# A change to a kernel

A Trainium2 kernel in raw Bass. Each change is traced through the code before it is run; then its result is given, and at the end why.

## The inputs

The reference program's inputs, by name, type and shape:

~~~text
x: float32 [64, 128, 128]
adj: int32 [64, 128, 128]
nodemask: float32 [64, 128]
L0_gnn_W_fwd: float32 [128, 128]
L0_gnn_W_bwd: float32 [128, 128]
L0_gnn_W_loop: float32 [128, 128]
L0_gnn_Wg_fwd: float32 [128, 128]
L0_gnn_Wg_bwd: float32 [128, 128]
L0_gnn_Wg_loop: float32 [128, 128]
L0_gnn_b_fwd: float32 [39, 128]
L0_gnn_b_bwd: float32 [39, 128]
L0_gnn_b_loop: float32 [1, 128]
L0_gnn_bg_fwd: float32 [39, 128]
L0_gnn_bg_bwd: float32 [39, 128]
L0_gnn_bg_loop: float32 [1, 128]
~~~

## The kernel

This version passes the check below.

~~~python
from contextlib import ExitStack
import numpy as np
import concourse.bass as bass
from concourse import mybir
F32 = mybir.dt.float32
F32R = mybir.dt.float32r
BF16 = mybir.dt.bfloat16
I32 = mybir.dt.int32
U32 = mybir.dt.uint32
ALU = mybir.AluOpType
ACT = mybir.ActivationFunctionType
AX = mybir.AxisListType
B = 64
N = 128
D = 128
R = 39
FIRST_REL = 2
EPS = 1e-5
HALF = 64
GB = 4
GROUPS = B // GB
RING = 4
ROUNDS = GROUPS // RING
WARM_UP = 12
WARM_STEP = 3
ACT_NORM = 3
ACT_NORM_END = (4, 4, 2, 1)
SPLIT = 1
STORE_LAG = 7
def gnn_resnorm_kernel(nc, x, adj, w_fwd, w_bwd, w_loop, wg_fwd, wg_bwd, wg_loop,
                       b_fwd, b_bwd, b_loop, bg_fwd, bg_bwd, bg_loop, out):
    x_g = x.rearrange("(g b) n d -> g n b d", b=GB)
    adj_g = adj.rearrange("(g b) n m -> g n b m", b=GB)
    out_g = out.rearrange("(g b) n d -> g n b d", b=GB)
    ctx = ExitStack()
    with ctx:
        def sb(name, shape, dt):
            return ctx.enter_context(nc.sbuf_tensor(name, shape, dt))
        def sem(name):
            return ctx.enter_context(nc.semaphore(name))
        def ring_sem(name):
            return [sem(f"{name}{k}") for k in range(RING)]
        ident = sb("ident", [128, 128], F32)
        shares = sb("shares", [128, 128], F32R)
        minus_half = sb("minus_half", [128, 2, GB], F32)
        w_nat = sb("w_nat", [128, 3, D], F32)
        wg_nat = sb("wg_nat", [128, 3, D], F32)
        wgT = sb("wgT", [128, 3, D], F32)
        wcat_hi = sb("wcat_hi", [128, 2, D], F32R)
        wcat_lo = sb("wcat_lo", [128, 2, D], F32R)
        bias_f = sb("bias_f", [128, 2, D], F32)
        bias_rows = sb("bias_rows", [128, 1, 2 * D], F32R)
        warm = sb("warm", [128, 1], F32)
        x_sb = sb("x_sb", [128, RING, GB, D], F32)
        adj_sb = sb("adj_sb", [128, RING, GB, N], I32)
        mask = sb("mask", [128, RING, GB, N], F32R)
        xT_hi = sb("xT_hi", [128, RING, GB * N], F32R)
        xT_lo = sb("xT_lo", [128, RING, GB * N], F32R)
        gate = sb("gate", [128, 2, GB, D], F32)
        vals = sb("vals", [128, RING, GB, D], F32)
        vals_hi = sb("vals_hi", [128, RING, SPLIT, D], F32R)
        vals_lo = sb("vals_lo", [128, RING, SPLIT, D], F32R)
        y = sb("y", [128, RING, GB, D], F32)
        o_sb = sb("o_sb", [128, RING, GB, D], F32)
        stats = sb("stats", [128, RING, GB, 3], F32)
        var_eps = sb("var_eps", [128, RING, GB], F32)
        neg_mean = sb("neg_mean", [128, RING, GB], F32)
        rstd = sb("rstd", [128, RING, GB], F32)
        shift = sb("shift", [128, RING, GB], F32)
        excess = sb("excess", [128, RING, GB, N], BF16)
        row_excess = sb("row_excess", [128, GROUPS], F32)
        row_max = sb("row_max", [128, 1], F32)
        all_max = sb("all_max", [1, 1], F32)
        general = sb("general", [1, 1], I32)
        wcat = sb("wcat", [128, 2, 3, D], F32)
        rel_b = sb("rel_b", [128, R, 2, D], F32)
        rel_bg = sb("rel_bg", [128, R, 2, D], F32)
        rel_id = sb("rel_id", [128, R], F32)
        gx = sb("gx", [128, D], F32)
        gadj = sb("gadj", [128, N], I32)
        gadj_pair = sb("gadj_pair", [128, 2, N], F32)
        gxT = sb("gxT", [128, N], F32)
        gh = sb("gh", [128, 2, 3, D], F32)
        gh_b = sb("gh_b", [128, 2, D], F32)
        gg_b = sb("gg_b", [128, 2, D], F32)
        ggate = sb("ggate", [128, 2, D], F32)
        gvals = sb("gvals", [128, 2, D], F32)
        gmask = sb("gmask", [128, 2, N], F32)
        gy = sb("gy", [128, D], F32)
        gbn = sb("gbn", [128, 6], F32)
        gmv = sb("gmv", [128, 2], F32)
        gve = sb("gve", [128, 1], F32)
        grstd = sb("grstd", [128, 1], F32)
        go = sb("go", [128, D], F32)
        xT_ps = [ctx.enter_context(nc.psum_tensor(f"xT_ps{i}", [128, 512], F32)) for i in range(2)]
        hg_ps = [ctx.enter_context(nc.psum_tensor(f"hg_ps{i}", [128, GB, 2, D], F32)) for i in range(2)]
        sum_ps = [ctx.enter_context(nc.psum_tensor(f"sum_ps{i}", [128, GB, D], F32)) for i in range(2)]
        weights_in = sem("weights_in")
        bias_in = sem("bias_in")
        ident_cleared = sem("ident_cleared")
        ident_ready = sem("ident_ready")
        const_ready = sem("const_ready")
        wT_done = sem("wT_done")
        wT_copied = sem("wT_copied")
        wprod_done = sem("wprod_done")
        wcat_step = sem("wcat_step")
        bias_step = sem("bias_step")
        x_in = ring_sem("x_in")
        adj_in = ring_sem("adj_in")
        mask_ready = ring_sem("mask_ready")
        adj_tested = ring_sem("adj_tested")
        xT_done = ring_sem("xT_done")
        hi_ready = ring_sem("hi_ready")
        lo_ready = ring_sem("lo_ready")
        hg_done = ring_sem("hg_done")
        gate_ready = ring_sem("gate_ready")
        vals_ready = ring_sem("vals_ready")
        vals_hi_ready = sem("vals_hi_ready")
        vals_split = ring_sem("vals_split")
        sums_done = ring_sem("sums_done")
        y_ready = ring_sem("y_ready")
        stats_ready = ring_sem("stats_ready")
        moments_ready = sem("moments_ready")
        rstd_ready = sem("rstd_ready")
        shift_ready = sem("shift_ready")
        o_ready_act = ring_sem("o_ready_act")
        o_ready_dve = ring_sem("o_ready_dve")
        stored = ring_sem("stored")
        half_projected = sem("half_projected")
        half_gated = sem("half_gated")
        half_valued = sem("half_valued")
        half_summed = sem("half_summed")
        waits_apart = sem("waits_apart")
        row_max_ready = sem("row_max_ready")
        row_max_T = sem("row_max_T")
        all_max_ready = sem("all_max_ready")
        general_ready = sem("general_ready")
        g_weights_in = sem("g_weights_in")
        g_rel_in = sem("g_rel_in")
        g_rel_id = sem("g_rel_id")
        g_wT_done = sem("g_wT_done")
        g_wT_copied = sem("g_wT_copied")
        g_wprod_done = sem("g_wprod_done")
        g_wcat_ready = sem("g_wcat_ready")
        g_in = sem("g_in")
        g_adj_f = sem("g_adj_f")
        g_T_done = sem("g_T_done")
        g_T_ready = sem("g_T_ready")
        g_h_done = sem("g_h_done")
        g_h_copied = sem("g_h_copied")
        g_loop_biased = sem("g_loop_biased")
        g_loop_h_biased = sem("g_loop_h_biased")
        g_loop_gate = sem("g_loop_gate")
        g_loop_vals = sem("g_loop_vals")
        g_loop_sum = sem("g_loop_sum")
        g_biased = sem("g_biased")
        g_h_biased = sem("g_h_biased")
        g_gate = sem("g_gate")
        g_vals = sem("g_vals")
        g_rel_sum = sem("g_rel_sum")
        g_stat = sem("g_stat")
        g_rstd = sem("g_rstd")
        g_o = sem("g_o")
        g_stored = sem("g_stored")
        def run_slots(eng, slot, lag, peeled=1):
            for s in range(peeled * RING):
                slot(s // RING, s % RING)
            with eng.Fori(peeled, ROUNDS) as rnd:
                for k in range(RING):
                    slot(rnd, k)
            for s in range(lag):
                slot(ROUNDS + s // RING, s % RING)
        def at(rnd, k, back):
            q = (k - back) // RING
            if isinstance(rnd, int) and not 0 <= rnd + q < ROUNDS:
                return None
            return (k - back) % RING, (rnd + q if q else rnd)
        def wait(eng, sems, group, unit=1):
            if group is not None:
                k, rnd = group
                eng.wait_ge(sems[k], (rnd + 1) * unit)
        def wait_apart(eng, one, value):
            eng.wait_ge(one, value)
            eng.sem_inc(waits_apart, 1)
        def parts(group):
            last = isinstance(group[1], int) and group == (RING - 1, ROUNDS - 1)
            return (range(0, GB // 2), range(GB // 2, GB)) if last else (range(GB),)
        def span(graphs):
            return slice(graphs[0], graphs[-1] + 1)
        def wait_part(eng, sems, half, group, graphs):
            if graphs[-1] < GB - 1:
                eng.wait_ge(half, 1)
            else:
                wait(eng, sems, group)
        def part_sem(sems, half, group, graphs):
            return half if graphs[-1] < GB - 1 else sems[group[0]]
        def sums_of(group, graphs):
            if 0 < graphs[0] and len(parts(group)) > 1:
                return xT_ps[0][:, graphs[0] * D:(graphs[-1] + 1) * D].rearrange("p (b d) -> p b d", d=D)
            return sum_ps[group[0] % 2][:, span(graphs), :]
        def act_norm(group):
            k, rnd = group
            return ACT_NORM_END[k] if isinstance(rnd, int) and rnd == ROUNDS - 1 else ACT_NORM
        def batch(group):
            k, rnd = group
            if isinstance(rnd, int) and rnd == ROUNDS - 1 and k >= RING - 2:
                return slice(k, k + 1)
            return slice(k - 1, k + 1) if k % 2 else None
        def batches(group):
            k, rnd = group
            last = isinstance(rnd, int) and (k, rnd) == (RING - 1, ROUNDS - 1)
            return rnd * (RING // 2) + k // 2 + 1 + last
        def o_free(eng, group):
            k, rnd = group
            eng.wait_ge(stored[k], 16 * (rnd + 1))
        def wait_all_stored(eng):
            for k in range(RING):
                eng.wait_ge(stored[k], 16 * (ROUNDS + 1))
        block = ctx.enter_context(nc.Block())
        @block.sync
        def _(sp):
            sp.dma_start(w_nat[:, 0, :], w_loop).then_inc(weights_in, 16)
            sp.dma_start(wg_nat[:, 0, :], wg_loop).then_inc(weights_in, 16)
            def slot(rnd, k):
                here = at(rnd, k, 0)
                if here is not None:
                    group = rnd * RING + k
                    if at(rnd, k, RING) is not None:
                        wait_apart(sp, adj_tested[k], rnd)
                        wait_apart(sp, mask_ready[k], rnd)
                        sp.dma_start(adj_sb[:, k, :, :], adj_g[group]).then_inc(adj_in[k], 16)
                        wait_apart(sp, y_ready[k], rnd)
                    if at(rnd, k, 1) is not None:
                        sp.dma_start(x_sb[:, k, :, :], x_g[group]).then_inc(x_in[k], 16)
                    if at(rnd, k, RING) is None:
                        for j in {0: (), 1: (0, 1)}.get(k, (k,)):
                            sp.dma_start(adj_sb[:, j, :, :], adj_g[j]).then_inc(adj_in[j], 16)
                back = at(rnd, k, STORE_LAG)
                if back is not None:
                    j = back[0]
                    wait_apart(sp, o_ready_act[j], back[1] + 1)
                    if act_norm(back) < GB:
                        wait_apart(sp, o_ready_dve[j], back[1] + 1)
                    sp.dma_start(out_g[back[1] * RING + j], o_sb[:, j, :, :]).then_inc(stored[j], 16)
            for k in range(RING):
                sp.sem_inc(stored[k], 16)
            run_slots(sp, slot, STORE_LAG, peeled=2)
            wait_all_stored(sp)
            sp.wait_ge(general_ready, 1)
            with sp.If(sp.value_load(general[0:1, 0:1]) != 0):
                for i, w in ((1, w_fwd), (2, w_bwd)):
                    sp.dma_start(w_nat[:, i, :], w).then_inc(g_weights_in, 16)
                for i, w in ((1, wg_fwd), (2, wg_bwd)):
                    sp.dma_start(wg_nat[:, i, :], w).then_inc(g_weights_in, 16)
                for i, (b, bg) in enumerate(((b_fwd, bg_fwd), (b_bwd, bg_bwd))):
                    sp.dma_start(rel_b[:, :, i, :], b.partition_broadcast(128)).then_inc(g_rel_in, 16)
                    sp.dma_start(rel_bg[:, :, i, :], bg.partition_broadcast(128)).then_inc(g_rel_in, 16)
                with sp.Fori(0, B) as b:
                    sp.dma_start(gx[:, :], x[b]).then_inc(g_in, 16)
                    sp.dma_start(gadj[:, :], adj[b]).then_inc(g_in, 16)
                    sp.wait_ge(g_o, b + 1)
                    sp.dma_start(out[b], go[:, :]).then_inc(g_stored, 16)
                    wait_apart(sp, g_stored, 16 * (b + 1))
        @block.gpsimd
        def _(pool):
            pool.memset(ident[:, :], 0.0).then_inc(ident_cleared, 1)
            pool.memset(shares[:, :].bitcast(F32), 1.0 / HALF).then_inc(const_ready, 1)
            pool.memset(minus_half[:, :, :], -0.5).then_inc(const_ready, 1)
            pool.wait_ge(ident_cleared, 1)
            pool.affine_select(out=ident[:, :], in_=ident[:, :], compare_op=ALU.not_equal, fill=1.0,
                               base=0, pattern=[[-1, 128]], channel_multiplier=1).then_inc(ident_ready, 1)
            pool.wait_ge(bias_in, 32)
            pool.tensor_scalar(bias_rows[:, 0, :], bias_f[:, :, :].rearrange("p a d -> p (a d)"),
                               1.0, 0.0, ALU.mult, ALU.add).then_inc(bias_step, 1)
            pool.wait_ge(bias_step, 1)
            pool.tensor_tensor(bias_rows[HALF:128, 0, :], bias_f[HALF:128, :, :].rearrange("p a d -> p (a d)"),
                               bias_rows[HALF:128, 0, :].bitcast(F32), ALU.subtract).then_inc(bias_step, 1)
            pool.wait_ge(bias_step, 2)
            pool.wait_ge(const_ready, 2)
            def make_mask(group):
                k, rnd = group
                wait(pool, sums_done, at(rnd, k, RING))
                wait_apart(pool, adj_in[k], 16 * (rnd + 1))
                pool.tensor_scalar(mask[:, k, :, :], adj_sb[:, k, :, :], 1.0, 0.0, ALU.mult, ALU.add)\
                    .then_inc(mask_ready[k], 1)
            def split_vals(group):
                k, rnd = group
                wait(pool, sums_done, at(rnd, k, RING))
                wait_apart(pool, vals_ready[k], rnd + 1)
                pool.tensor_scalar(vals_hi[:, k, :, :], vals[:, k, GB - SPLIT:, :], 1.0, 0.0, ALU.mult, ALU.add)\
                    .then_inc(vals_hi_ready, 1)
                pool.wait_ge(vals_hi_ready, rnd * RING + k + 1)
                pool.tensor_tensor(vals_lo[:, k, :, :], vals[:, k, GB - SPLIT:, :], vals_hi[:, k, :, :].bitcast(F32),
                                   ALU.subtract).then_inc(vals_split[k], 1)
            def make_rstd(group):
                ks = batch(group)
                pool.wait_ge(moments_ready, batches(group))
                pool.tensor_tensor(rstd[:, ks, :], var_eps[:, ks, :], minus_half[:, 0:ks.stop - ks.start, :], ALU.pow)\
                    .then_inc(rstd_ready, 1)
                pool.wait_ge(rstd_ready, batches(group))
                pool.tensor_tensor(shift[:, ks, :], neg_mean[:, ks, :], rstd[:, ks, :], ALU.mult)\
                    .then_inc(shift_ready, 1)
            def slot(rnd, k):
                here, split, measured = at(rnd, k, 0), at(rnd, k, 2), at(rnd, k, 3)
                if here is not None and True:
                    make_mask(here)
                if split is not None and len(parts(split)) == 1:
                    split_vals(split)
                if here is not None and not True:
                    make_mask(here)
                if measured is not None and batch(measured) is not None:
                    make_rstd(measured)
            run_slots(pool, slot, 3)
            wait_all_stored(pool)
            pool.wait_ge(general_ready, 1)
            with pool.If(pool.value_load(general[0:1, 0:1]) != 0):
                pool.iota(rel_id[:, :], pattern=[[1, R]], base=FIRST_REL, channel_multiplier=0,
                          allow_small_or_imprecise_dtypes=True).then_inc(g_rel_id, 1)
                with pool.Fori(0, B) as b:
                    wait_apart(pool, g_in, 32 * (b + 1))
                    pool.tensor_copy(gadj_pair[:, 1, :], gadj[:, :]).then_inc(g_adj_f, 1)
                    wait_apart(pool, g_stat, 3 * b + 3)
                    pool.tensor_scalar(gve[:, :], gmv[:, 1:2], EPS, 1.0, ALU.add, ALU.mult).then_inc(g_rstd, 1)
                    pool.wait_ge(g_rstd, 2 * b + 1)
                    pool.tensor_tensor(grstd[:, :], gve[:, :], minus_half[:, 0, 0:1], ALU.pow).then_inc(g_rstd, 1)
        @block.tensor
        def _(pe):
            def keep_busy(n):
                for _ in range(n):
                    pe.transpose(hg_ps[1][:, 0, 0, :], ident[:, :], ident[:, :])
            def transpose_x(group, k):
                wait(pe, x_in, group, 16)
                for b in range(GB):
                    t = pe.transpose(xT_ps[k % 2][:, b * N:(b + 1) * N], x_sb[:, k, b, :], ident[:, :])
                t.then_inc(xT_done[k], 1)
            pe.wait_ge(ident_ready, 1)
            keep_busy(WARM_UP)
            pe.wait_ge(weights_in, 32)
            pe.transpose(sum_ps[0][:, 0, :], w_nat[:, 0, :], ident[:, :])
            pe.transpose(sum_ps[0][:, 1, :], wg_nat[:, 0, :], ident[:, :]).then_inc(wT_done, 1)
            transpose_x((0, 0), 0)
            pe.wait_ge(wT_copied, 1)
            pe.matmul(sum_ps[1][:, 0, :], w_nat[:, 0, :], wgT[:, 0, :], start=True, stop=True)\
                .then_inc(wprod_done, 1)
            def start_with_bias(k):
                for b in range(0, GB, 2):
                    pe.matmul(hg_ps[k % 2][:, b:b + 2, :, :].rearrange("p b a d -> p b (a d)"), shares[:, :],
                              bias_rows[:, :, :].broadcast_to([128, 2, 2 * D]), start=True, stop=True)
            def project_hi(k, graphs):
                for b in graphs:
                    for w in (wcat_hi, wcat_lo):
                        pe.matmul(hg_ps[k % 2][:, b, :, :], xT_hi[:, k, b * N:(b + 1) * N], w[:, :, :],
                                  start=False, stop=True, skip_group_check=True)
            def project_lo(k, graphs):
                for b in graphs:
                    mm = pe.matmul(hg_ps[k % 2][:, b, :, :], xT_lo[:, k, b * N:(b + 1) * N], wcat_hi[:, :, :],
                                   start=False, stop=True, skip_group_check=True)
                return mm
            def project(k, graphs):
                project_hi(k, graphs)
                return project_lo(k, graphs)
            def aggregate(group):
                k = group[0]
                wait(pe, mask_ready, group)
                for graphs in parts(group):
                    wait_part(pe, vals_ready, half_valued, group, graphs)
                    split = len(parts(group)) == 1
                    for b in graphs[:-SPLIT] if split else graphs:
                        mm = pe.matmul(sums_of(group, graphs)[:, b - graphs[0], :], mask[:, k, b, :].bitcast(F32),
                                       vals[:, k, b, :], start=True, stop=True)
                    if not split:
                        mm.then_inc(part_sem(sums_done, half_summed, group, graphs), 1)
            def aggregate_split(group):
                k = group[0]
                wait(pe, vals_split, group)
                for i in range(SPLIT):
                    b = GB - SPLIT + i
                    pe.matmul(sum_ps[k % 2][:, b, :], mask[:, k, b, :], vals_hi[:, k, i, :], start=True, stop=False)
                    mm = pe.matmul(sum_ps[k % 2][:, b, :], mask[:, k, b, :], vals_lo[:, k, i, :],
                                   start=False, stop=True)
                mm.then_inc(sums_done[k], 1)
            def slot(rnd, k):
                here, projected, summed = at(rnd, k, 0), at(rnd, k, 1), at(rnd, k, 2)
                j = (k - 1) % RING
                early = isinstance(rnd, int) and rnd == 0 and k < 2
                last = projected is not None and len(parts(projected)) > 1
                def transpose_here():
                    if here is not None:
                        wait(pe, lo_ready, at(rnd, k, 2))
                        transpose_x(here, k)
                if early and k:
                    transpose_here()
                if projected is not None:
                    if early:
                        pe.wait_ge(bias_step, 2)
                    wait(pe, vals_ready, at(rnd, k, 3))
                    start_with_bias(j)
                    if early:
                        pe.wait_ge(wcat_step, 4)
                    wait(pe, hi_ready, projected)
                    project_hi(j, range(0, 2))
                    wait(pe, lo_ready, projected)
                    mm = project_lo(j, range(0, 2))
                    if last:
                        mm.then_inc(half_projected, 1)
                        project(j, range(2, 4)).then_inc(hg_done[j], 1)
                if not early:
                    transpose_here()
                if projected is not None and not last:
                    project(j, range(2, 3))
                if summed is not None:
                    wait(pe, y_ready, at(rnd, k, 4))
                    aggregate(summed)
                if projected is not None and not last:
                    project(j, range(3, 4)).then_inc(hg_done[j], 1)
                if summed is not None and len(parts(summed)) == 1:
                    aggregate_split(summed)
            run_slots(pe, slot, 2)
            pe.wait_ge(row_max_ready, 1)
            pe.transpose(xT_ps[0][0:1, 0:128], row_max[:, 0:1], ident[:, :]).then_inc(row_max_T, 1)
            wait_all_stored(pe)
            pe.wait_ge(general_ready, 1)
            with pe.If(pe.value_load(general[0:1, 0:1]) != 0):
                pe.wait_ge(g_weights_in, 64)
                for i in range(3):
                    pe.transpose(xT_ps[0][:, i * 128:(i + 1) * 128], w_nat[:, i, :], ident[:, :])
                for i in range(3):
                    t = pe.transpose(xT_ps[1][:, i * 128:(i + 1) * 128], wg_nat[:, i, :], ident[:, :])
                t.then_inc(g_wT_done, 1)
                pe.wait_ge(g_wT_copied, 1)
                for i in range(3):
                    mm = pe.matmul(sum_ps[0][:, i, :], w_nat[:, i, :], wgT[:, i, :], start=True, stop=True)
                mm.then_inc(g_wprod_done, 1)
                pe.wait_ge(g_wcat_ready, 2)
                with pe.Fori(0, B) as b:
                    pe.wait_ge(g_adj_f, b + 1)
                    pe.transpose(xT_ps[0][:, 0:128], gx[:, :], ident[:, :])
                    pe.transpose(xT_ps[0][:, 128:256], gadj_pair[:, 1, :], ident[:, :]).then_inc(g_T_done, 1)
                    pe.wait_ge(g_T_ready, b + 1)
                    for i in range(2):
                        mm = pe.matmul(hg_ps[i][:, 0:2, :, :].rearrange("p b a d -> p (b a d)")[:, 0:3 * D],
                                       gxT[:, :], wcat[:, i, :, :], start=True, stop=True)
                    mm.then_inc(g_h_done, 1)
                    pe.wait_ge(g_loop_vals, b + 1)
                    pe.matmul(sum_ps[0][:, 0, :], gmask[:, 0, :], gvals[:, 0, :], start=True, stop=False,
                              skip_group_check=True).then_inc(g_loop_sum, 1)
                    with pe.Fori(0, R) as r:
                        pe.wait_ge(g_vals, b * R + r + 1)
                        for i in range(2):
                            mm = pe.matmul(sum_ps[0][:, 0, :], gmask[:, i, :], gvals[:, i, :], start=False,
                                           stop=False, skip_group_check=True)
                        mm.then_inc(g_rel_sum, 1)
        @block.scalar
        def _(act):
            act.dma_start(x_sb[:, 0, :, :], x_g[0]).then_inc(x_in[0], 16)
            act.dma_start(bias_f[:, 0, :], b_loop.partition_broadcast(128)).then_inc(bias_in, 16)
            act.dma_start(bias_f[:, 1, :], bg_loop.partition_broadcast(128)).then_inc(bias_in, 16)
            act.wait_ge(ident_ready, 1)
            act.activation(warm[:, :], ident[:, 0:1], ACT.Sigmoid)
            def copy_hi(group):
                k, rnd = group
                wait(act, xT_done, group)
                wait(act, hg_done, at(rnd, k, RING))
                act.activation(xT_hi[:, k, :], xT_ps[k % 2][:, :], ACT.Copy).then_inc(hi_ready[k], 1)
            def make_gate(group):
                k, rnd = group
                wait(act, vals_ready, at(rnd, k, 2))
                for graphs in parts(group):
                    wait_part(act, hg_done, half_projected, group, graphs)
                    act.activation(gate[:, k % 2, span(graphs), :], hg_ps[k % 2][:, span(graphs), 1, :],
                                   ACT.Sigmoid).then_inc(part_sem(gate_ready, half_gated, group, graphs), 1)
            def normalise(group, graphs):
                k, rnd = group
                if graphs[0] == 0:
                    act.wait_ge(shift_ready, batches(group))
                    o_free(act, group)
                for b in graphs:
                    a = act.activation(o_sb[:, k, b, :], y[:, k, b, :], ACT.Identity,
                                       bias=shift[:, k, b:b + 1], scale=rstd[:, k, b:b + 1])
                if graphs[-1] == act_norm(group) - 1:
                    a.then_inc(o_ready_act[k], 1)
            def test(group):
                k, rnd = group
                wait(act, adj_in, group, 16)
                act.activation(excess[:, k, :, :], adj_sb[:, k, :, :].bitcast(U32), ACT.Relu, bias=-1.0,
                               accum_out=row_excess[:, bass.ds(rnd * RING + k, 1)]).then_inc(adj_tested[k], 1)
            def slot(rnd, k):
                here, gated, normalised = at(rnd, k, 0), at(rnd, k, 1), at(rnd, k, 5)
                copy_hi(here)
                if normalised is not None:
                    normalise(normalised, range(0, ACT_NORM - 1))
                if gated is not None:
                    make_gate(gated)
                if normalised is not None:
                    normalise(normalised, range(ACT_NORM - 1, ACT_NORM))
                test(here)
            run_slots(act, slot, 0, peeled=2)
            make_gate((RING - 1, ROUNDS - 1))
            for group in [(RING - 1, ROUNDS - 2)] + [(k, ROUNDS - 1) for k in range(RING)]:
                normalise(group, range(0, act_norm(group)))
            wait_all_stored(act)
            act.wait_ge(general_ready, 1)
            with act.If(act.value_load(general[0:1, 0:1]) != 0):
                with act.Fori(0, B) as b:
                    act.wait_ge(g_loop_biased, b + 1)
                    act.activation(ggate[:, 0, :], gg_b[:, 0, :], ACT.Sigmoid).then_inc(g_loop_gate, 1)
                    with act.Fori(0, R) as r:
                        act.wait_ge(g_biased, b * R + r + 1)
                        act.activation(ggate[:, :, :], gg_b[:, :, :], ACT.Sigmoid).then_inc(g_gate, 1)
        @block.vector
        def _(dve):
            dve.wait_ge(wT_done, 1)
            dve.tensor_copy(wgT[:, 0, :], sum_ps[0][:, 1, :]).then_inc(wT_copied, 1)
            def split_weights(part, ps, step):
                dve.tensor_copy(wcat_hi[:, part, :], ps).then_inc(wcat_step, 1)
                dve.wait_ge(wcat_step, step + 1)
                dve.tensor_tensor(wcat_lo[:, part, :], ps, wcat_hi[:, part, :].bitcast(F32), ALU.subtract)\
                    .then_inc(wcat_step, 1)
            split_weights(0, sum_ps[0][:, 0, :], 0)
            dve.wait_ge(wprod_done, 1)
            split_weights(1, sum_ps[1][:, 0, :], 2)
            def copy_lo(group):
                k, rnd = group
                wait(dve, hg_done, at(rnd, k, RING))
                wait(dve, hi_ready, group)
                dve.tensor_tensor(xT_lo[:, k, :], xT_ps[k % 2][:, :], xT_hi[:, k, :].bitcast(F32), ALU.subtract)\
                    .then_inc(lo_ready[k], 1)
            def make_vals(group):
                k, rnd = group
                wait(dve, sums_done, at(rnd, k, RING))
                for graphs in parts(group):
                    wait_part(dve, gate_ready, half_gated, group, graphs)
                    dve.tensor_tensor(vals[:, k, span(graphs), :], hg_ps[k % 2][:, span(graphs), 0, :],
                                      gate[:, k % 2, span(graphs), :], ALU.mult)\
                        .then_inc(part_sem(vals_ready, half_valued, group, graphs), 1)
            def make_y(group, graphs):
                k, rnd = group
                wait(dve, o_ready_act, at(rnd, k, RING))
                wait(dve, o_ready_dve, at(rnd, k, RING))
                wait_part(dve, sums_done, half_summed, group, graphs)
                stt = dve.scalar_tensor_tensor(out=y[:, k, span(graphs), :], in0=sums_of(group, graphs),
                                               scalar=0.0, in1=x_sb[:, k, span(graphs), :], op0=ALU.max, op1=ALU.add)
                if graphs[-1] == GB - 1:
                    stt.then_inc(y_ready[k], 1)
            def measure(group):
                k = group[0]
                wait(dve, y_ready, group)
                for b in range(0, GB, 2):
                    st = dve.bn_stats(stats[:, k, b:b + 2, :].rearrange("p b s -> p (b s)"),
                                      y[:, k, b:b + 2, :].rearrange("p b d -> p d b"))
                st.then_inc(stats_ready[k], 1)
            def scale_moments(group):
                ks = batch(group)
                wait(dve, stats_ready, group)
                dve.tensor_scalar(var_eps[:, ks, :], stats[:, ks, :, 2], 1.0 / D, EPS, ALU.mult, ALU.add)
                dve.tensor_scalar(neg_mean[:, ks, :], stats[:, ks, :, 1], -1.0, 0.0, ALU.mult, ALU.add)\
                    .then_inc(moments_ready, 1)
            def normalise(group):
                k, rnd = group
                wait_apart(dve, rstd_ready, batches(group))
                wait_apart(dve, stored[k], 16 * (rnd + 1))
                for b in range(act_norm(group), GB):
                    ts = dve.tensor_scalar(o_sb[:, k, b, :], y[:, k, b, :], stats[:, k, b, 1:2],
                                           rstd[:, k, b:b + 1], ALU.subtract, ALU.mult)
                ts.then_inc(o_ready_dve[k], 1)
            def slot(rnd, k):
                gated, summed, normalised = at(rnd, k, 1), at(rnd, k, 2), at(rnd, k, 5)
                copy_lo(at(rnd, k, 0))
                if summed is not None:
                    make_y(summed, range(GB))
                if gated is not None:
                    make_vals(gated)
                if summed is not None:
                    measure(summed)
                if normalised is not None:
                    normalise(normalised)
                if summed is not None and batch(summed) is not None:
                    scale_moments(summed)
            run_slots(dve, slot, 0, peeled=2)
            before, last = (RING - 2, ROUNDS - 1), (RING - 1, ROUNDS - 1)
            make_vals(last)
            normalise((RING - 1, ROUNDS - 2))
            make_y(before, range(GB))
            make_y(last, parts(last)[0])
            measure(before)
            make_y(last, parts(last)[1])
            scale_moments(before)
            measure(last)
            scale_moments(last)
            for k in range(RING):
                if act_norm((k, ROUNDS - 1)) < GB:
                    normalise((k, ROUNDS - 1))
            wait(dve, adj_tested, (RING - 1, ROUNDS - 1))
            dve.tensor_reduce(row_max[:, :], row_excess[:, :], AX.X, ALU.max).then_inc(row_max_ready, 1)
            dve.wait_ge(row_max_T, 1)
            dve.tensor_reduce(all_max[:, :], xT_ps[0][0:1, 0:128], AX.X, ALU.max).then_inc(all_max_ready, 1)
            dve.wait_ge(all_max_ready, 1)
            dve.tensor_scalar(general[:, :], all_max[:, :], 0.0, None, ALU.is_gt).then_inc(general_ready, 1)
            wait_all_stored(dve)
            dve.wait_ge(general_ready, 1)
            with dve.If(dve.value_load(general[0:1, 0:1]) != 0):
                dve.wait_ge(g_wT_done, 1)
                dve.tensor_copy(wgT[:, :, :], xT_ps[1][:, 0:3 * D].rearrange("p (a d) -> p a d", a=3))\
                    .then_inc(g_wT_copied, 1)
                dve.tensor_copy(wcat[:, 0, :, :], xT_ps[0][:, 0:3 * D].rearrange("p (a d) -> p a d", a=3))\
                    .then_inc(g_wcat_ready, 1)
                dve.wait_ge(g_wprod_done, 1)
                dve.tensor_copy(wcat[:, 1, :, :], sum_ps[0][:, 0:3, :]).then_inc(g_wcat_ready, 1)
                dve.wait_ge(g_rel_in, 64)
                dve.wait_ge(g_rel_id, 1)
                with dve.Fori(0, B) as b:
                    dve.wait_ge(g_T_done, b + 1)
                    dve.tensor_copy(gxT[:, :], xT_ps[0][:, 0:128])
                    dve.tensor_copy(gadj_pair[:, 0, :], xT_ps[0][:, 128:256]).then_inc(g_T_ready, 1)
                    dve.wait_ge(g_h_done, b + 1)
                    for i in range(2):
                        cp = dve.tensor_copy(gh[:, i, :, :], hg_ps[i][:, 0:2, :, :]
                                             .rearrange("p b a d -> p (b a) d")[:, 0:3, :])
                    cp.then_inc(g_h_copied, 1)
                    dve.wait_ge(g_h_copied, b + 1)
                    dve.tensor_tensor(gg_b[:, 0, :], gh[:, 1, 0, :], bias_f[:, 1, :], ALU.add)\
                        .then_inc(g_loop_biased, 1)
                    dve.tensor_tensor(gh_b[:, 0, :], gh[:, 0, 0, :], bias_f[:, 0, :], ALU.add)\
                        .then_inc(g_loop_h_biased, 1)
                    dve.tensor_scalar(gmask[:, 0, :], gadj_pair[:, 1, :], 1.0, None, ALU.is_equal)
                    dve.wait_ge(g_loop_gate, b + 1)
                    dve.wait_ge(g_loop_h_biased, b + 1)
                    dve.tensor_tensor(gvals[:, 0, :], gh_b[:, 0, :], ggate[:, 0, :], ALU.mult)\
                        .then_inc(g_loop_vals, 1)
                    dve.wait_ge(g_T_ready, b + 1)
                    wait_apart(dve, g_loop_sum, b + 1)
                    with dve.Fori(0, R) as r:
                        dve.tensor_tensor(gg_b[:, :, :], gh[:, 1, 1:3, :], rel_bg[:, r, :, :], ALU.add)\
                            .then_inc(g_biased, 1)
                        dve.tensor_tensor(gh_b[:, :, :], gh[:, 0, 1:3, :], rel_b[:, r, :, :], ALU.add)\
                            .then_inc(g_h_biased, 1)
                        dve.tensor_scalar(gmask[:, :, :], gadj_pair[:, :, :], rel_id[:, bass.ds(r, 1)], None,
                                          ALU.is_equal)
                        dve.wait_ge(g_gate, b * R + r + 1)
                        dve.wait_ge(g_h_biased, b * R + r + 1)
                        dve.tensor_tensor(gvals[:, :, :], gh_b[:, :, :], ggate[:, :, :], ALU.mult)\
                            .then_inc(g_vals, 1)
                        dve.wait_ge(g_rel_sum, b * R + r + 1)
                    dve.scalar_tensor_tensor(out=gy[:, :], in0=sum_ps[0][:, 0, :], scalar=0.0, in1=gx[:, :],
                                             op0=ALU.max, op1=ALU.add).then_inc(g_stat, 1)
                    dve.wait_ge(g_stat, 3 * b + 1)
                    dve.bn_stats(gbn[:, :], gy[:, :]).then_inc(g_stat, 1)
                    wait_apart(dve, g_stat, 3 * b + 2)
                    dve.bn_aggr(gmv[:, :], gbn[:, :]).then_inc(g_stat, 1)
                    dve.wait_ge(g_rstd, 2 * b + 2)
                    dve.tensor_scalar(go[:, :], gy[:, :], gmv[:, 0:1], grstd[:, 0:1], ALU.subtract, ALU.mult)\
                        .then_inc(g_o, 1)
_INS = ["x", "adj"] + [f"L0_gnn_{p}_{d}" for p in ("W", "Wg", "b", "bg") for d in ("fwd", "bwd", "loop")]
def kernel(**inputs):
    import concourse.bacc as bacc
    from concourse.bass_utils import run_bass_kernel_spmd
    nc = bacc.Bacc("TRN2", target_bir_lowering=False, num_devices=1)
    arrays, args = {}, []
    for name in _INS:
        a = np.ascontiguousarray(inputs[name])
        arrays[f"in_{name}"] = a
        args.append(nc.dram_tensor(f"in_{name}", a.shape, mybir.dt.from_np(a.dtype), kind="ExternalInput").ap())
    out = nc.dram_tensor("out", (B, N, D), F32, kind="ExternalOutput").ap()
    gnn_resnorm_kernel(nc, *args, out)
    result = run_bass_kernel_spmd(nc, [arrays], core_ids=[0])
    return result.results[0]["out"]
~~~

## The check

Each version is built for the chip and then run in the instruction-level simulator with its race detector on. The run must end, and the outputs must be finite and agree with the reference within bounds. A version can fail by a data race, a semaphore race, a deadlock, NaN or inf, wrong values, a read of memory that it has not written, or a refusal by the build. The simulator fills memory that was never written with NaN and refuses most reads of bytes that still belong to an earlier tile.

## Change 1, to the kernel above

~~~diff
--- before.py
+++ after.py
@@ -302,11 +302,11 @@
                     .then_inc(shift_ready, 1)
             def slot(rnd, k):
                 here, split, measured = at(rnd, k, 0), at(rnd, k, 2), at(rnd, k, 3)
-                if here is not None and True:
+                if here is not None and False:
                     make_mask(here)
                 if split is not None and len(parts(split)) == 1:
                     split_vals(split)
-                if here is not None and not True:
+                if here is not None and False:
                     make_mask(here)
                 if measured is not None and batch(measured) is not None:
                     make_rstd(measured)
~~~

### Trace

1. The diff, in order.
   - Hunk line 1: in the gpsimd block's `slot`, `if here is not None and True:` becomes `and False`. It guards the first `make_mask(here)`, which touches `mask`, `adj_sb`, `adj_in`, `sums_done`, `mask_ready` and `waits_apart`.
   - Hunk line 2: `and not True` becomes `and False`, guarding the second `make_mask(here)`, placed after `split_vals`.

2. Does either call survive? The old pair was True and False, so one call ran per slot. The new pair is False and False. These are Python values evaluated while the instructions are emitted, so no `make_mask` is emitted in the peeled round, in the `Fori` body, or in the tail. The tail slots have `here` None in any case.

3. What goes with the call: `wait(pool, sums_done, at(rnd, k, RING))`, `wait_apart(pool, adj_in[k], 16 * (rnd + 1))`, the `tensor_scalar` into `mask[:, k, :, :]`, and `.then_inc(mask_ready[k], 1)`. Does another instruction write `mask` or increment `mask_ready`? No other line names `mask` as an output; `gmask` is a different buffer. `mask_ready` appears elsewhere only in two waits: SP's `wait_apart(sp, mask_ready[k], rnd)` and PE's `wait(pe, mask_ready, group)`. Each `mask_ready[k]` therefore stays at 0.

4. PE, first trips.
   - Slot 0 has `early` true and no projected group; it emits nothing, since group 0 was transposed earlier by `transpose_x((0, 0), 0)`.
   - Slot 1 transposes group 1, waits `bias_step` 2 and `wcat_step` 4, and projects group 0, giving `hg_done[0]` = 1.
   - Slot 2 waits `hi_ready[1]` and `lo_ready[1]`, projects graphs 0 and 1 of group 1, transposes group 2, projects graph 2, then enters `aggregate((0, 0))`. `wait` becomes `pe.wait_ge(mask_ready[0], 1)`. The value is 0, so PE stops here, before any matmul reads `mask`. Unwritten `mask` bytes are therefore not read.

5. Do the prerequisites reach that point? `bias_step` reaches 2 from the two Pool instructions before `run_slots`, unchanged. `wcat_step` reaches 4 through `split_weights` twice. ACT's `copy_hi` supplies `hi_ready` for groups 0 and 1, and DVE's `copy_lo` supplies `lo_ready`. `x_in` is supplied by ACT's load and SP's round 0 loads, which have no mask wait. PE does reach the mask wait.

6. Can another engine free it?
   - DVE: slot 1 issues `copy_lo` of group 1 and `make_vals` of group 0; slot 2 issues `copy_lo` of group 2, then `make_y` of group 0 waits `sums_done[0]` >= 1. That increment follows `aggregate_split`, behind PE's stopped wait.
   - ACT: slot 2 copies group 2, then `make_gate` of group 1 needs `hg_done[1]`, which PE emits after `aggregate`. It stops.
   - Pool: slot 2 runs `split_vals((0, 0))` once `vals_ready[0]` is 1. Slot 3 wants `vals_ready[1]` >= 1, which DVE has not reached. It stops.
   - SP: round 0 completes, with `STORE_LAG` giving no store. Round 1, k = 0 passes `adj_tested[0]` >= 1, then stops at `mask_ready[0]` >= 1.
   All five engines are waiting.

7. Could a race be met earlier, through the removed waits? `split_vals` carries its own `sums_done` wait for slot reuse. In round 0 it writes `vals_hi[:, 0]` and `vals_lo[:, 0]` for the first time, ordered after `vals_ready[0]`, with `vals_hi_ready` >= 1 between its two instructions. The second load of `adj_sb[:, 0]` is never issued, because SP is held at the mask wait. The `adj_in` wait removed from Pool protected only the removed read; ACT's `test` has its own. No unordered pair appears before the stop.

8. A middle trip (round 5) and the last (round 3 at most for `ROUNDS` = 4, so round 5 does not exist): correction, `GROUPS` is 16 and the rounds are 0 to 3. A middle trip at round 2 would want `mask_ready[k]` >= 3 and the last >= 4; none is reached.

9. New operands: none, so there is no operand fault for the build to refuse. NaN in `mask` would matter only if PE passed its wait, which it does not. The forecast is a hang certain on every schedule: PE waits for a `mask_ready[0]` increment that no emitted instruction makes, and the rest stops behind it.

Verdict before the run: it deadlocks (chance of passing: 1 in 100).

### Result

The version deadlocked.

~~~text
DeadlockException: Deadlock detected!
simulate(): machine quiescent with 20 timeline(s) still parked — deadlock:
  core 0 I-1033: parked on SemWait { wait: SyncWait { sync_type: semaphore, id: 155, ant_name: Some("sums_done0"), wait_mode: sem_ge_imm, wait_value: Some(1), wait_reg: None }, receive_overhead_ns: 7 }
  core 0 I-306: parked on SemWait { wait: SyncWait { sync_type: semaphore, id: 147, ant_name: Some("vals_ready1"), wait_mode: sem_ge_imm, wait_value: Some(1), wait_reg: None }, receive_overhead_ns: 8 }
  core 0 I-495: parked on SemWait { wait: SyncWait { sync_type: semaphore, id: 118, ant_name: Some("mask_ready0"), wait_mode: sem_ge_imm, wait_value: Some(1), wait_reg: None }, receive_overhead_ns: 12 }
  core 0 I-68: parked on SemWait { wait: SyncWait { sync_type: semaphore, id: 118, ant_name: Some("mask_ready0"), wait_mode: sem_ge_imm, wait_value: Some(1), wait_reg: None }, receive_overhead_ns: 0 }
[cut]
~~~

## Trying a fix

Steps 2 to 4 hold: I-495 and I-68 park on mask_ready0, semaphore 118, value 1, because both guards are `False`. I-1033 (sums_done0) and I-306 (vals_ready1) are downstream, as in step 6; the cut hides other lines. One call must run; the later guard keeps the first line's change.

~~~diff
--- before.py
+++ after.py
@@ -307,5 +307,5 @@
                 if split is not None and len(parts(split)) == 1:
                     split_vals(split)
-                if here is not None and False:
+                if here is not None and not False:
                     make_mask(here)
                 if measured is not None and batch(measured) is not None:
~~~

Each group again gets one mask and one mask_ready increment, now after `split_vals`. The risk is a cycle: Pool at group g first needs vals_ready of g-2, which needs sums of g-3 and older masks only, all emitted earlier. Mask g is first needed two PE slots later. `make_mask` keeps its own sums_done and adj_in waits, so buffer reuse and semaphore counts stay ordered. A hidden second fault looks unlikely. Chance of passing: 92 in 100.

The patched version passed the check.

The run confirms the build, the outputs and a check without deadlock; the patched version was not run on a chip. It cures the fault and keeps the first changed line, giving up the chance to make mask g before Pool waits for `vals_ready` of g-2. "older masks only" is false: that wait also needs `x_in` of g-1, as `copy_lo` and PE's transpose show, a load that needs no newer mask.

## Why change 1 failed

The rule comes from the code: a wait whose increment is never emitted cannot end. Before the change, `True` and `not True` were complementary, so every slot with a `here` group emitted `make_mask` once. The Trainium skill's page on debugging hangs names unsatisfiable semaphore waits as a cause of kernel hangs, so a chip would hang too; not run.

The trace in hindsight. The forecast was right, and for the right cause. Steps 2 to 4 decided it, and step 6 named the semaphores that the printed entries show.

Step 8 opened with a false "A middle trip (round 5)". `GROUPS` is 64 / 4 = 16 and `ROUNDS` is 16 / 4 = 4, so rounds run 0 to 3; the same step corrected it.

On step 7, the check reported the deadlock and printed no race. ACT's stop at `hg_done[1]` is in no printed entry and rests on the code alone.

To carry over. When a change alters build-time conditions around a call, evaluate every guard of that call and check that exactly the needed one still emits it. If none does, list the semaphore increments inside it and find which engines still wait on them.
